# A change to a kernel

A Trainium2 kernel in Tile. Each change is traced through the code before it is run; then its result is given, and at the end why.

## The inputs

The reference program's inputs, by name, type and shape:

~~~text
x: float32 [2, 512, 256]
ctx_1024: float32 [2, 1024, 256]
mask_BxS2_if0: int32 [2, 1024]
g_xattn: float32 [4]
g_ffn: float32 [4]
L0_xattn_Wk: float32 [256, 256]
L0_xattn_bk: float32 [256]
L0_xattn_Wv: float32 [256, 256]
L0_xattn_bv: float32 [256]
L0_xattn_Wq: float32 [256, 256]
L0_xattn_bq: float32 [256]
L0_xattn_Woff: float32 [80, 256]
L0_xattn_boff: float32 [80]
L0_xattn_Wo: float32 [256, 256]
L0_xattn_bo: float32 [256]
L0_ffn_rhs: float32 [256, 256]
L1_xattn_Wq: float32 [16, 256, 8]
L1_xattn_Wk: float32 [16, 256, 8]
L1_xattn_Wv: float32 [16, 256, 8]
L1_xattn_Wo: float32 [128, 256]
L1_ffn_Wg: float32 [256, 8]
L1_ffn_bg: float32 [8]
L1_ffn_W1: float32 [8, 256, 1024]
L1_ffn_W2: float32 [8, 1024, 256]
L2_xattn_Wq: float32 [256, 256]
L2_xattn_bq: float32 [256]
L2_xattn_Wk: float32 [256, 256]
L2_xattn_bk: float32 [256]
L2_xattn_Wv: float32 [256, 256]
L2_xattn_bv: float32 [256]
L2_xattn_Wo: float32 [256, 256]
L2_xattn_bo: float32 [256]
L2_ffn_w1_w: float32 [1024, 256]
L2_ffn_w1_s: float32 [1024]
L2_ffn_w2_w: float32 [1024, 256]
L2_ffn_w2_s: float32 [1024]
L2_ffn_h1_w: float32 [1024, 1024]
L2_ffn_h1_s: float32 [1024]
L2_ffn_h2_w: float32 [1024, 1024]
L2_ffn_h2_s: float32 [1024]
L2_ffn_w3_w: float32 [256, 1024]
L2_ffn_w3_s: float32 [256]
L3_xattn_Wq: float32 [256, 32]
L3_xattn_bq: float32 [32]
L3_xattn_Wk: float32 [256, 32]
L3_xattn_bk: float32 [32]
L3_xattn_Wv: float32 [256, 32]
L3_xattn_bv: float32 [32]
L3_xattn_Wo: float32 [32, 256]
L3_xattn_bo: float32 [256]
L3_ffn_W_r: float32 [256, 256]
L3_ffn_W_k: float32 [256, 256]
L3_ffn_W_v: float32 [256, 256]
L3_ffn_mu_r: float32 [256]
L3_ffn_mu_k: float32 [256]
~~~

## The kernel

This version passes the check below. Parts that the changes do not touch are left out, as marked.

~~~python
from contextlib import ExitStack
import numpy as np
import concourse.bacc as bacc
import concourse.bass as bass
import concourse.tile as tile
from concourse import mybir
from concourse.bass import ts
from concourse.bass_utils import run_bass_kernel_spmd
from concourse.masks import make_identity
from concourse._compat import with_exitstack
# ... lines 11 to 16 stand in the diff
P = 128
B, S, D = 2, 512, 256
M = 1024
T = B * S
NB = T // P
BPB = S // P
DC = D // P
NH0, NK, HD0 = 16, 5, 16
NSMP = NH0 * NK
HID = 1024
HC = HID // P
NE = 8
CAP = 192
HCAP = CAP // 2
LN_EPS = 1e-5
MAGIC = 12582912.0
ROWS = {
    "g": 8, "boff": 80, "bq0": 256, "bo0": 256, "bg": 8,
    "bo2": 256, "w3s": 256, "bo3": 256,
}
COLS = {
    "bk0": 2, "bv0": 2, "bq0": 2, "heads": 64, "bq2": 4, "bk2": 2, "bv2": 2, "bv3": 1, "bk3": 1, "w1s": 8, "w2s": 8, "h1s": 8, "h2s": 8,
    "bq3": 2, "mur": 2, "muk": 2, "ends": 28,
}
def _offsets(sizes):
    at, out = 0, {}
    for name, n in sizes.items():
        out[name] = slice(at, at + n)
        at += n
    return out, at
ROW_AT, NROW = _offsets(ROWS)
COL_AT, NCOL = _offsets(COLS)
def ts_(i, n):
    return slice(i * n, (i + 1) * n)
def _bc(ap, shape):
    return ap.broadcast_to(shape)
class _Net:
    def __init__(self, ctx: ExitStack, tc: tile.TileContext, d, out):
# ... lines 55 to 60 left out
        self.sm = pool("sm", 3)
        self.pss = pool("pss", 2, space=bass.MemoryType.PSUM)
        self.ps1 = pool("ps1", 4, space=bass.MemoryType.PSUM)
        self.dram = pool("dram", 1, space=bass.MemoryType.DRAM)
        self.flip = 0
    def after_layer_0(self):
        self.big = self.ctx.enter_context(self.tc.tile_pool(name="big", bufs=1))
    def wide(self, name):
        return lambda shape: self.big.tile(shape, F32, tag="wide", name=name, bufs=4)
    def copy(self, out, in_):
        self.flip ^= 1
        if self.flip:
            self.nc.scalar.copy(out, in_)
        else:
            self.nc.vector.tensor_copy(out, in_)
    def row(self, name):
        return self.rows[:, ROW_AT[name]]
    def col(self, name):
        return self.cols[:, COL_AT[name]]
    def weight(self, name, k, n, pool, tag, **kw):
        w = pool.tile([P, k // P, n], F32, tag=tag, name=f"w_{name}", **kw)
        self.nc.sync.dma_start(w, self.d[name].rearrange("(c p) n -> p c n", p=P))
        return w
    def setup(self):
# ... lines 85 to 94 left out
        self.ones = self.const.tile([P, P], F32, name="ones")
        nc.vector.memset(self.ones, 1.0)
        self.tg = self.const.tile([P, 8], F32, name="tg")
    def load_context(self, half, b):
        for dc in range(DC):
            at = b * M + half * S
            self.nc.sync.dma_start(
                self.ctxT[:, dc, b, ts(half, S)], self.d["ctxT"][ts(dc, P), at : at + S]
# ... lines 103 to 106 left out
    def statistics(self, blocks=range(NB), in_order=False):
        nc = self.nc
        stay = self.tc.keep_in_program_order if in_order else lambda i: i
        st = self.sm.tile([P, NB, 6], F32, tag="st", name="st")
        mv = self.sm.tile([P, NB, 2], F32, tag="mv", name="mv")
# ... lines 112 to 114 left out
        rs = self.sm.tile([P, NB], F32, tag="rs", name="rs")
# ... lines 116 to 122 left out
        nb = self.sm.tile([P, NB], F32, tag="nb", name="nb")
        at = slice(blocks.start, blocks.stop)
        nc.vector.scalar_tensor_tensor(
            nb[:, at], mean[:, at], -1.0, rs[:, at], ALU.mult, ALU.mult
        )
        return mean, rs, nb
    def normalized(self, n, stats, h=None):
        if h is None:
            h = self.wk.tile([P, D], F32, tag="h", name="h", bufs=2)
        if len(stats) == 2:
            mean, rs = stats
            self.nc.vector.tensor_scalar(
                h, self.x[:, n, :], mean[:, n : n + 1], rs[:, n : n + 1], ALU.subtract, ALU.mult
            )
        else:
            _, rs, nb = stats
            self.nc.scalar.activation(
                h, self.x[:, n, :], AF.Identity, bias=nb[:, n : n + 1], scale=rs[:, n : n + 1]
            )
        return h
    def norm_transposed(self, blocks=range(NB), hT=None, in_order=False):
        stats = self.statistics(blocks, in_order)
        if hT is None:
            hT = self.hp.tile([P, DC, T], F32, tag="hT", name="hT")
        for n2 in range(blocks.start // 2, blocks.stop // 2):
            tp = self.ps1.tile([P, DC, 2, P], F32, tag="one", name="tp")
            for k in range(2):
                h = self.normalized(2 * n2 + k, stats)
                for dc in range(DC):
                    self.nc.tensor.transpose(tp[:, dc, k, :], h[:, ts(dc, P)], self.ident)
            self.copy(hT[:, :, ts(n2, 2 * P)], tp.rearrange("p c k t -> p c (k t)"))
        return hT
    def gated(self, bias, gate):
        t = self.wk.tile([P, D], F32, tag="bias", name="bias", bufs=1)
        self.nc.gpsimd.tensor_scalar(t, bias, self.tg[:, gate : gate + 1], None, ALU.mult)
# ... lines 158 to 161 left out
    def residual(self, n, ps, gate):
        nc = self.nc
        nc.vector.scalar_tensor_tensor(
            self.x[:, n, :], ps, self.tg[:, gate : gate + 1], self.x[:, n, :], ALU.mult, ALU.add
        )
    def project_out(self, n, o, width, w, gate, bank, copy):
# ... lines 168 to 174 left out
        copy(oT[:cp, :ncc, :], tp[:cp, :ncc, :])
        ps = bank(D)
# ... lines 177 to 180 left out
        self.residual(n, ps, gate)
    def sampled_attention(self):
        nc, tc = self.nc, self.tc
        with ExitStack() as ctx:
            lp = ctx.enter_context(tc.tile_pool(name="l0", bufs=1))
            self.ctx0 = lp.tile([P, DC, T], F32, name="ctx0")
            bad = lp.tile([P, 1], I32, name="bad")
            ln = lp.tile([P, 4, B], F32, name="ln")
            hT = self.hp.tile([P, DC, T], F32, tag="hT", name="hT")
            with tc.tile_pool(name="l0w", bufs=1) as wp:
                wq, wo = self.window_attention(lp, wp, hT, ln, bad)
            flag = nc.values_load(bad[0:1, 0:1], min_val=0, max_val=1)
            with tc.If(flag != 0):
                self.gathered_attention(hT, wq, ln)
            for n in range(NB):
                ps = self.ps1.tile([P, D], F32, tag="one", name="pso0")
# ... lines 197 to 202 left out
    def lengths(self, ln, mi):
        nc = self.nc
        mf = self.sm.tile([P, B, M // P], F32, tag="mf", name="mf")
        self.tc.keep_in_program_order(nc.vector.tensor_copy(mf, mi))
        ms = self.sm.tile([P, B], F32, tag="ms", name="ms")
        nc.vector.tensor_reduce(ms, mf, AX.X, ALU.add)
        pm = self.ps1.tile([P, B], F32, tag="one", name="pm")
        nc.tensor.matmul(pm, lhsT=self.ones, rhs=ms, start=True, stop=True)
# ... lines 211 to 216 left out
    def positions(self, lp):
        NS = NB * NSMP
        ii = lp.tile([P, NS], I32, tag="pr", bufs=6, name="ii")
# ... lines 220 to 226 left out
    def projected(self, w, c, b, src, tag="one"):
        ps = self.ps1.tile([P, S], F32, tag="one", name="pkv")
        for dc in range(DC):
            self.nc.tensor.matmul(
                ps, lhsT=w[:, dc, ts(c, P)], rhs=src[dc], start=(dc == 0), stop=(dc == DC - 1)
            )
        return ps
    def window_attention(self, op, lp, hT, ln, bad):
# ... lines 235 to 237 left out
        wq = self.weight("wqT0", D, D, op, "wq")
        wk = self.weight("wkT0", D, D, lp, "wk")
# ... lines 240 to 242 left out
        woff = self.weight("woffT0", D, NSMP, lp, "woff")
        first = ROW_AT["boff"].stop
        nc.sync.dma_start(self.rows[:, :first], self.d["rows"][:first].partition_broadcast(P))
        mask = self.sm.tile([P, B, M // P], I32, tag="mi", name="mi")
        nc.sync.dma_start(mask, self.d["mask"].rearrange("b (p c) -> p b c", p=P))
        warm = self.sm.tile([P, 1], F32, tag="ms", name="warm")
        tc.keep_in_program_order(nc.scalar.activation(warm, self.ones[:, :1], AF.Sqrt))
        self.load_context(0, 1)
        wv = self.weight("wvT0", D, D, lp, "wv")
# ... lines 252 to 256 left out
        ends = self.col("ends").rearrange("p (c b n) -> p c b n", c=DC, b=B)
        rT = self.weight("rhsT", D, D, lp, "rhsT")
        context = self.context_1(lp)
        next(context)
        wo = self.weight("woT0", D, D, op, "wo")
        heads = self.col("heads").rearrange("p (c h) -> p c h", c=DC)
        KW = lp.tile([P, DC, B, 520], F32, name="KW")
        VW = lp.tile([P, DC, B, 520], F32, name="VW")
        def inside(to, w, bias, b, c):
            ps = self.projected(w, c, b, [self.ctxT[:, dc, b, :S] for dc in range(DC)])
            nc.scalar.activation(
                to[:, c, b, 5 : 5 + S], ps, AF.Identity, bias=self.col(bias)[:, c : c + 1]
            )
        def edges(to, w, bias):
            ps = self.ps1.tile([P, DC, B, 7], F32, tag="one", name="edge")
            for c in range(DC):
# ... lines 273 to 277 left out
                for at, n in ((0, 5), (5, 2)):
                    nc.scalar.activation(
                        to[:, c, :, at + (at > 0) * S : at + (at > 0) * S + n],
                        ps[:, c, :, at : at + n], AF.Identity,
                        bias=self.col(bias)[:, c : c + 1],
                    )
        qT = lp.tile([P, DC, T], F32, name="qT0")
        def query(b, c):
            ps = self.projected(wq, c, b, [hT[:, dc, ts(b, S)] for dc in range(DC)])
            nc.scalar.activation(
                qT[:, c, ts(b, S)], ps, AF.Identity, bias=self.col("bq0")[:, c : c + 1]
            )
        self.norm_transposed(range(BPB), hT, in_order=True)
# ... lines 291 to 295 left out
        self.norm_transposed(range(BPB, NB), hT, in_order=True)
        edges(KW, wk, "bk0")
        shift = lp.tile([P, 5], F32, name="shift")
        for j, c in enumerate((2.0, 1.0, 0.0, -1.0, 0.5)):
# ... lines 300 to 311 left out
        A = lp.tile([P, NB, W, NH0], F32, name="A")
        nc.gpsimd.memset(A[:, :, NK:, :], 0.0)
        def between(n):
            for _ in range(n):
                next(context, None)
        def scores(b, sT):
            ps = [self.ps1.tile([P, S], F32, tag="one", name=f"ps0{w4}") for w4 in range(2)]
            for c in range(DC):
                q2 = _bc(qT[:, c, ts(b, S)].unsqueeze(1), [P, 2, S])
                for w4 in range(2):
                    for w2 in range(2):
                        w = 4 * w4 + 2 * w2
                        k = KW[:, c, b, w : w + S]
                        two = bass.AP(
# ... lines 326 to 328 left out
                        nc.vector.tensor_tensor(pr, q2, two, ALU.mult)
                        for i in range(2):
                            r = 32 * (2 * w2 + i)
# ... lines 332 to 336 left out
            for w4 in range(2):
                nc.scalar.copy(sT[:, w4, :], ps[w4])
            yield
        def by_token(sT):
            s = self.pss.tile([P, BPB, 2, 4, 32], F32, tag="sc", name="s0")
# ... lines 342 to 347 left out
        def transposed(b):
            tp = self.ps1.tile([P, BPB, P], F32, tag="one", name="tpA")
# ... lines 350 to 353 left out
            nc.scalar.copy(AT[:, ts(b, S)], tp.rearrange("p k t -> p (k t)"))
        def values(b, pool_adds):
            n = 1 if pool_adds else 2
            acc, due = [], []
            def sums():
                c, odd, pvs = due.pop()
                if odd == 0:
                    acc.append(self.ps1.tile([P, S], F32, tag="one", name="acc"))
# ... lines 362 to 368 left out
                if odd:
                    nc.scalar.copy(self.ctx0[:, c, ts(b, S)], acc[c])
            for c in range(DC):
                for odd in range(2):
                    pw = [self.pss.tile([P, 2, S], F32, tag="sc", name="pw0") for _ in range(2)]
# ... lines 374 to 379 left out
                    if due:
                        sums()
# ... lines 382 to 384 left out
                    for k, pv in enumerate(pvs):
# ... lines 386 to 393 left out
                    due.append((c, odd, pvs))
                    yield
            sums()
# ... lines 397 to 411 left out
        for k, _ in enumerate(scores(0, sT[0])):
# ... lines 413 to 417 left out
        for k, _ in enumerate(scores(1, sT[1])):
# ... lines 419 to 423 left out
        next(first_weights)
# ... lines 425 to 432 left out
        next(of_1)
        nc.vector.tensor_tensor(fine[:, :B], fine[:, :B], fine[:, B:], ALU.mult)
        ps = self.ps1.tile([P, B], F32, tag="one", name="pcnt")
        nc.tensor.matmul(ps, lhsT=self.ones, rhs=fine[:, :B], start=True, stop=True)
        cnt = lp.tile([P, 1], F32, name="cnt")
        nc.vector.tensor_reduce(cnt, ps, AX.X, ALU.add)
# ... lines 439 to 441 left out
        for _ in values(0, True):
            next(of_1, None)
# ... lines 444 to 447 left out
        for k, _ in enumerate(values(1, True)):
# ... lines 449 to 453 left out
    def near_locations(self, lp, b, qT, woff, ln, pos, bp, below, shift, hat, fine):
        nc = self.nc
        N5 = BPB * NSMP
        ps = self.ps1.tile([P, BPB, NSMP], F32, tag="one", name="poff")
# ... lines 458 to 468 left out
        at = slice(b * N5, (b + 1) * N5)
        scale = lambda to, fr: nc.vector.tensor_scalar(
            to, fr, float(M) / float(M - 1), -0.5, ALU.mult, ALU.add
        )
        scale(t, u)
        nc.vector.tensor_tensor(t, t, pos[:, at], ALU.subtract)
# ... lines 475 to 477 left out
        scale(q, q)
        nc.vector.tensor_tensor(q, q, pos[:, at.start : at.start + NSMP], ALU.subtract)
# ... lines 480 to 484 left out
        nc.scalar.activation(h, h, AF.Relu, bias=self.ones[:, 0:1], scale=-1.0)
# ... lines 486 to 490 left out
        nc.vector.tensor_reduce(fine[:, b : b + 1], t, AX.X, ALU.max)
        nc.vector.tensor_scalar(fine[:, b : b + 1], fine[:, b : b + 1], 1.5, None, ALU.is_lt)
        f = fine[:, B + b : B + b + 1]
        nc.vector.tensor_reduce(f, u, AX.X, ALU.max)
        nc.vector.tensor_tensor(f, f, ln[:, 0, b : b + 1], ALU.is_lt)
    def window_weights(self, lp, b, s, hat, A):
# ... lines 497 to 501 left out
        sc, t = new("sc0", N5), new("sc1", N5)
        sw = s.rearrange("p n a w h -> p n (a w) h")
        for j in range(4):
            to = sc if j == 0 else t
            nc.vector.tensor_tensor(
                dims(to), h[j], sw[:, :, j : j + NK, :NH0].rearrange("p n w h -> p n h w"), ALU.mult
            )
            if j:
                nc.vector.tensor_tensor(sc, sc, t, ALU.add)
        by_head = lambda x: x.rearrange("p (g k) -> p g k", k=NK)
        mx = new("mx0", N5 // NK)
        flat = [P, N5 // NK, NK]
        nc.vector.tensor_reduce(mx, by_head(sc), AX.X, ALU.max)
        nc.vector.tensor_tensor(by_head(sc), by_head(sc), _bc(mx.unsqueeze(2), flat), ALU.subtract)
        nc.scalar.activation(sc, sc, AF.Exp, scale=0.5 * HD0**-0.5)
# ... lines 517 to 522 left out
        for j in range(4):
            at = A[:, b * BPB : (b + 1) * BPB, j : j + NK, :].rearrange("p n w h -> p n h w")
# ... lines 525 to 531 left out
    def gathered_attention(self, hT, wq, ln):
        nc, tc = self.nc, self.tc
        with ExitStack() as ctx:
# ... lines 535 to 540 left out
            for b in range(B):
                for j in range(M // P):
                    ps = self.pss.tile([P, 2, 512], F32, tag="sc", name="pkv")
# ... lines 544 to 552 left out
                    kv = lp.tile([P, NH0, 2, 32], F32, tag="kv", bufs=2, name="kv")
# ... lines 554 to 568 left out
                ps = self.ps1.tile([P, D], F32, tag="one", name="pq")
# ... lines 570 to 576 left out
            HB = NH0 // 2
            HS = HB * NK
# ... lines 579 to 596 left out
                tp = self.ps1.tile([P, DC, P], F32, tag="one", name="tpg")
# ... lines 598 to 614 left out
            ps = self.ps1.tile([P, NSMP], F32, tag="one", name="poff")
# ... lines 616 to 658 left out
        for w, at in ((wa, 0.0), (wb, -1.0)):
# ... lines 660 to 672 left out
    def sampled_block(self, l2, g, wa, wb, q, o, HB, HS):
        nc = self.nc
        kv = l2.tile([P, HS, 32], F32, tag="kvi", name="kvi")
# ... lines 676 to 687 left out
        sc = self.sm.tile([P, HB, NK], F32, tag="sc0", name="sc0")
# ... lines 689 to 692 left out
        nc.scalar.activation(sc, sc, AF.Exp, scale=HD0**-0.5)
# ... lines 694 to 722 left out
        tp = self.ps1.tile([P, DC, D], BF16, tag="one", name="tpr")
# ... lines 724 to 729 left out
        ps = self.ps1.tile([P, D], F32, tag="one", name="prs")
# ... lines 731 to 745 left out
        nc.vector.tensor_reduce(la, h4, AX.X, ALU.max, apply_absolute_value=True)
        nc.vector.tensor_scalar(la, la, 1e-12, 1.0 / 127.0, ALU.max, ALU.mult)
        nc.vector.reciprocal(lr, la)
        tp = self.pss.tile([P, BPB, DC, P], BF16, tag="sc", name="tpq")
# ... lines 750 to 757 left out
        ps = self.pss.tile([P, BPB, D], F32, tag="sc", name="pi8")
# ... lines 759 to 787 left out
    def keys(self, name, w, c, n, HD, bias, staged):
        nc = self.nc
        heads = slice(c * P // HD, c * P // HD + n // HD)
        for b in range(B):
            for t in range(M // 512):
                ps = self.ps1.tile([P, 512], F32, tag="one", name="pk")
# ... lines 794 to 806 left out
                at = b * M + t * 512
# ... lines 808 to 812 left out
                ps = self.ps1.tile([P, n], F32, tag="one", name="pv")
# ... lines 814 to 825 left out
    def context_1(self, lp):
# ... lines 827 to 830 left out
        v1 = [lp.tile([P, 512], F32, name=f"v1st{k}") for k in range(2)]
# ... lines 832 to 836 left out
        def to(b, j, ps):
# ... lines 838 to 842 left out
            at = ts(b * (M // P) + j, P)
# ... lines 844 to 847 left out
    def context_2(self):
# ... lines 849 to 852 left out
        V = [self.big.tile([P, M // P, 512], F32, tag=f"v{b}", name=f"V{b}") for b in range(B)]
        own = [self.own_columns(v.rearrange("p j c -> p (j c)"), 16) for v in V]
        def to(b, j, ps):
            nc.scalar.copy(own[b][:, ts(j, 16), :], ps.rearrange("p (h f) -> p h f", f=16))
        def keys():
            wk3 = self.weight("wk3", D, 32, self.wk, "wproj")
            for c in range(2):
                yield from self.keys("l2", wk, c, P, 16, "bk2", staged)
            yield from self.keys("l3", wk3, 0, 32, 4, "bk3", staged)
        return V, self.by_key(wv, D, to), keys()
    def loaded_keys(self, name, H, HD):
        nc = self.nc
        KT = []
        for g in range(H // 4):
            k = self.wide("KT")([P, B, M])
            nc.gpsimd.memset(k, 0.0)
            for h in range(4):
                nc.sync.dma_start(
                    k[32 * h : 32 * h + HD + 1].rearrange("r b m -> r (b m)"),
                    self.kd[name][4 * g + h],
                )
            KT.append(k)
        return KT
    def loaded_values(self, name, H):
        V = []
        for b in range(B):
            v = self.big.tile([P, M // P, H * 32], F32, tag=f"v{b}", name=f"V{b}")
            self.nc.sync.dma_start(
                v, self.vd[name][ts(b, M)].rearrange("(j p) c -> p j c", p=P)
            )
            V.append(v)
        return V
    def attention(
        self, name, KT, V, H, HD, scale, gate, before, bq=None, bv=None, bo=None, aside=None
    ):
# ... lines 888 to 892 left out
        wq = self.weight(f"{name}_wq", D, G * P, self.wk, "wproj")
# ... lines 894 to 897 left out
        banks = [self.ps1.tile([P, S], F32, tag="one", name=f"bank{k}") for k in range(4)]
        turn = iter(range(1 << 20))
        def bank(n):
            return banks[next(turn) % 4][:, :n]
        hT = self.hp.tile([P, DC, T], F32, tag="hT", name="hT")
        QT = self.big.tile([P, G, T], F32, tag="q", name="QT")
        def queries(b):
            stats = self.statistics(range(b * BPB, (b + 1) * BPB))
            yield
            for n2 in range(b * BPB // 2, (b + 1) * BPB // 2):
                tp = bank(S).rearrange("p (c k t) -> p c k t", c=DC, k=2)
                for k in range(2):
                    h = self.normalized(2 * n2 + k, stats)
                    for dc in range(DC):
                        nc.tensor.transpose(tp[:, dc, k, :], h[:, ts(dc, P)], self.ident)
                nc.scalar.copy(hT[:, :, ts(n2, 2 * P)], tp.rearrange("p c k t -> p c (k t)"))
                yield
            for c in range(G):
                ps = bank(S)
                for dc in range(DC):
                    nc.tensor.matmul(
                        ps, lhsT=wq[:, dc, ts(c, P)], rhs=hT[:, dc, ts(b, S)],
                        start=(dc == 0), stop=(dc == DC - 1),
                    )
                if bq is not None:
                    nc.scalar.activation(
                        QT[:, c, ts(b, S)], ps, AF.Identity, bias=self.col(bq)[:, c : c + 1]
                    )
                else:
                    nc.scalar.copy(QT[:, c, ts(b, S)], ps)
# ... lines 928 to 931 left out
        for _ in first:
            next(second, None)
# ... lines 934 to 937 left out
        if bo is not None:
            ps = bank(D)
            for c in range(nch):
                t = self.wk.tile([P, P], F32, tag="qt", name="bvb")
                nc.vector.tensor_scalar(
                    t[:rows], self.ones[:rows], self.col(bv)[:rows, c : c + 1], None, ALU.mult
# ... lines 944 to 949 left out
            bias = self.gated(t, gate)
            self.add_bias(bias, 0)
        nms = [
            self.sm.tile([P, BPB, 4, 32], F32, tag=f"nms{k}", name=f"nms{k}", bufs=1)
# ... lines 954 to 958 left out
        N = len(groups)
# ... lines 960 to 962 left out
        part, augmented, later, out = {}, {}, [], {}
        def largest(u, ring=False):
# ... lines 965 to 967 left out
            if s == 0:
                part[n] = self.sm.tile([P, BPB, 2, 4], F32, tag="part", name="part", bufs=2)
            if ring:
                sc = [bank(512), bank(512)]
            else:
                both = self.pss.tile([P, 2, 512], F32, tag="sc", name="scores")
                sc = [both[:, 0, :], both[:, 1, :]]
            for i in range(2):
                r = 32 * (2 * pair + i)
                nc.tensor.matmul(
                    sc[i], lhsT=QT[r : r + 32, g, (b * BPB + k) * P : (b * BPB + k + 1) * P],
                    rhs=KT[g][r : r + 32, b, ts(half, 512)], start=True, stop=True,
                )
            to = part[n][:, k, half, 2 * pair : 2 * pair + 2]
            if ring:
                for i in range(2):
                    nc.vector.tensor_reduce(to[:, i : i + 1], sc[i], AX.X, ALU.max, negate=True)
            else:
                nc.vector.tensor_reduce(to, both, AX.X, ALU.max, negate=True)
        def augment(n):
            b, g = groups[n]
            nm = nms[n % 2]
            nc.vector.tensor_tensor(
                nm[:, :, :, HD], part[n][:, :, 0, :], part[n][:, :, 1, :], ALU.min
# ... lines 992 to 1000 left out
        def exponentials(n, j, e, sT):
# ... lines 1002 to 1008 left out
            for h, t in sT.items():
                nc.scalar.activation(e[:, h, :], t, AF.Exp, scale=scale)
        def values(n, j, e, at_end):
# ... lines 1012 to 1018 left out
            if j == 0:
                part["oT"] = self.big.tile([P, S], F32, tag="avT", name="avT", bufs=2)
                (nc.vector.tensor_copy if at_end else nc.scalar.copy)(part["oT"], po)
            elif at_end:
                nc.vector.tensor_tensor(part["oT"], part["oT"], po, ALU.add)
            else:
                t = self.big.tile([P, S], F32, tag="avj", name="avj", bufs=2)
                nc.scalar.copy(t, po)
                nc.gpsimd.tensor_tensor(part["oT"], part["oT"], t, ALU.add)
        def divided(n):
            b, g = groups[n]
            oT = part["oT"]
            if g == 0:
                out[b] = self.big.tile([P, BPB, HV], F32, tag="o4", name="o4", bufs=2)
# ... lines 1033 to 1037 left out
            rc = self.sm.tile([P, BPB, 4], F32, tag="rc", name="rc", bufs=2)
# ... lines 1039 to 1047 left out
        def finished(b, k):
            copy = self.copy if b else nc.vector.tensor_copy
            self.project_out(b * BPB + k, out[b][:, k, :], HV, wo, gate, bank, copy)
# ... lines 1051 to 1057 left out
        def up_to(u, lead=False):
            nonlocal ahead
            while ahead < min(u, N * NU):
                largest(ahead, lead and ahead // 2 % 2 == 1)
                ahead += 1
                if ahead % NU == 0:
                    later.append([2, augment, ahead // NU - 1])
                yield
        for k, _ in enumerate(up_to(LEAD, True)):
            run_later()
            if k % 2:
                next(second, None)
# ... lines 1070 to 1076 left out
        for n in range(N):
            b, g = groups[n]
            for j in range(NU // 2):
                at_end = ahead >= N * NU
                if at_end and not started:
                    started = True
                    for k in range(BPB):
                        later.append([2 + 3 * k, finished, 0, k])
                e = self.big.tile([P, 4, S], F32, tag="e", name="e", bufs=4)
                if at_end:
                    run_later()
                    sT = {h: bank(S) for h in range(2)}
                    both = self.pss.tile([P, 2, S], F32, tag="sc", name="sT")
# ... lines 1090 to 1097 left out
                later.append([LAG, values, n, j, e, at_end])
            later.append([LAG + 2, divided, n])
            if b and g == G - 1:
                warm = self.sm.tile([P, 1], F32, tag="ms", name="warm")
                self.tc.keep_in_program_order(
                    nc.scalar.activation(warm, self.ones[:, :1], AF.Sqrt)
                )
                for k in range(BPB):
                    later.append([LAG + 3, finished, b, k])
        while later:
            run_later()
    def moe_ffn(self, gate):
        nc, d = self.nc, self.d
        wg = self.weight("wg", D, NE, self.sm, "wg", bufs=1)
        def load(e):
            w1 = self.wide("w1e")([P, DC, HID])
            nc.sync.dma_start(w1, d["W1"][e].rearrange("(c p) n -> p c n", p=P))
            w2 = self.wide("w2e")([P, HC, D])
            nc.sync.dma_start(w2, d["W2"][e].rearrange("(c p) n -> p c n", p=P))
            return w1, w2
        ws = {e: load(e) for e in range(2)}
        V, values, keys = self.context_2()
        for _ in range(3):
            next(values)
        stats = self.statistics()
        rows = self.big.tile([P, NB, D], F32, tag="q", name="rows_h")
        hT = self.hp.tile([P, DC, T], F32, tag="hT", name="hT")
        for n2 in range(NB // 2):
            tp = self.ps1.tile([P, DC, 2, P], F32, tag="one", name="tp")
            for k in range(2):
                n = 2 * n2 + k
                nc.vector.tensor_scalar(
                    rows[:, n, :], self.x[:, n, :], stats[0][:, n : n + 1], stats[1][:, n : n + 1],
                    ALU.subtract, ALU.mult,
# ... lines 1132 to 1134 left out
            self.copy(hT[:, :, ts(n2, 2 * P)], tp.rearrange("p c k t -> p c (k t)"))
        p, dest, some, many = self.gates(gate, hT, wg, values)
        sent = []
        for n in range(NB):
            sent.append(
# ... lines 1140 to 1146 left out
            for other in sent[:-1]:
                self.tc.declare_no_dep(sent[-1].ins, other.ins, reason="rows to different places")
        xes = {}
        def fetch(e, eng):
            xes[e] = self.big.tile([HCAP, 2, D], F32, tag="avT", name="xe", bufs=2)
# ... lines 1152 to 1166 left out
        flag = nc.values_load(many[0:1, 0:1], min_val=0, max_val=1)
        with self.tc.If(flag != 0):
            self.all_experts(hT, p)
        def arrive(e):
            xe = xes[e]
            tp = self.ps1.tile([P, DC, 2, HCAP], F32, tag="one", name="tpx")
# ... lines 1173 to 1178 left out
            self.copy(xeT, tp.rearrange("p c t s -> p c (t s)"))
            return xeT
        def hidden(xeT, w1):
            h1 = self.big.tile([P, HC, CAP], F32, tag="e", name="h1", bufs=4)
            for fp in range(HC // 4):
                ps = self.pss.tile([P, 2, 2, 256], F32, tag="sc", name="ph1")
                for k in range(4):
                    for dc in range(DC):
                        nc.tensor.matmul(
                            ps[:, k // 2, k % 2, :CAP], lhsT=w1[:, dc, ts(4 * fp + k, P)],
                            rhs=xeT[:, dc, :], start=(dc == 0), stop=(dc == DC - 1),
                        )
                for k2 in range(2):
                    to, fr = h1[:, 4 * fp + 2 * k2 : 4 * fp + 2 * k2 + 2, :], ps[:, k2, :, :CAP]
                    if k2:
                        nc.vector.tensor_scalar(to, fr, 0.0, None, ALU.max)
                    else:
                        nc.scalar.activation(to, fr, AF.Relu)
            return h1
        def leave(e, h1, w2):
            for t in range(2):
                ps = self.ps1.tile([HCAP, D], F32, tag="one", name="py")
                for fc in range(HC):
                    nc.tensor.matmul(
                        ps, lhsT=h1[:, fc, ts(t, HCAP)], rhs=w2[:, fc, :],
                        start=(fc == 0), stop=(fc == HC - 1),
                    )
                y = self.big.tile([HCAP, D], F32, tag="avj", name="ye", bufs=2)
                self.copy(y, ps)
                nc.scalar.dma_start(self.yg[e * CAP + t * HCAP : e * CAP + (t + 1) * HCAP], y)
        before = None
        for e in range(NE):
# ... lines 1211 to 1213 left out
            h1 = hidden(xeT, ws[e][0])
            if before is not None:
                leave(*before)
            before = (e, h1, ws[e][1])
            if e + 1 < NE and e + 1 not in ws:
                ws[e + 1] = load(e + 1)
        leave(*before)
        KT = self.loaded_keys("l2", 16, 16)
        def rest(blocks, bank):
            y = self.big.tile([P, BPB, D], F32, tag="e", name="yn", bufs=4)
            for k, n in enumerate(blocks):
# ... lines 1225 to 1230 left out
            for k, n in enumerate(blocks):
# ... lines 1232 to 1236 left out
        return KT, V, rest
    def gates(self, gate, hT, wg, other):
        nc = self.nc
        ps = self.ps1.tile([P, NB, NE], F32, tag="one", name="plg")
        for n in range(NB):
            for dc in range(DC):
                nc.tensor.matmul(
                    ps[:, n, :], lhsT=hT[:, dc, ts(n, P)], rhs=wg[:, dc, :],
                    start=(dc == 0), stop=(dc == DC - 1),
                )
        for _ in range(6):
            next(other)
        sh = [P, NB, NE]
        new = lambda k, shape, dt=F32: self.sm.tile(shape, dt, tag=f"gt{k}", name=f"gt{k}", bufs=1)
        p, r, q = new(0, sh), new(1, [P, NB]), new(2, sh)
        nc.vector.tensor_tensor(p, ps, _bc(self.row("bg").unsqueeze(1), sh), ALU.add)
        nc.vector.tensor_reduce(r, p, AX.X, ALU.max)
        nc.vector.tensor_tensor(p, p, _bc(r.unsqueeze(2), sh), ALU.subtract)
        nc.scalar.activation(p, p, AF.Exp)
        nc.vector.tensor_reduce(r, p, AX.X, ALU.add)
# ... lines 1257 to 1259 left out
        nc.vector.tensor_reduce(r, p, AX.X, ALU.max)
        nc.vector.tensor_tensor(q, p, _bc(r.unsqueeze(2), sh), ALU.is_equal)
        nc.vector.tensor_tensor(q, q, _bc(rk.unsqueeze(1), sh), ALU.mult)
        nc.vector.tensor_reduce(r, q, AX.X, ALU.max)
# ... lines 1264 to 1269 left out
        flat = lambda t: t.rearrange("p n e -> p (n e)")
        pr = self.ps1.tile([P, NB, NE], F32, tag="one", name="prk")
        nc.tensor.matmul(flat(pr), lhsT=self.upper, rhs=flat(q), start=True, stop=False)
        nc.tensor.matmul(flat(pr), lhsT=self.ones, rhs=flat(qc[:, :NB, :]), start=False, stop=True)
        pd = self.ps1.tile([P, NB + 1, NE], F32, tag="one", name="pd")
        nc.tensor.matmul(flat(pd[:, :NB, :]), lhsT=self.ones, rhs=flat(p), start=True, stop=True)
        nc.tensor.matmul(pd[:, NB, :], lhsT=self.ones, rhs=qc[:, NB, :], start=True, stop=True)
        for _ in range(2):
            next(other)
        t, own, home = new(6, sh), new(7, [P, NB]), new(8, [P, NB])
        nc.vector.tensor_tensor(t, q, pr, ALU.mult)
        nc.vector.tensor_reduce(own, t, AX.X, ALU.add)
        nc.vector.tensor_tensor(t, q, _bc(self.first.unsqueeze(1), sh), ALU.mult)
        nc.vector.tensor_reduce(home, t, AX.X, ALU.add)
        nc.vector.tensor_tensor(home, home, own, ALU.add)
        nc.vector.tensor_scalar(own, own, float(CAP), None, ALU.is_ge)
        t2, dest = new(9, [P, NB]), new(10, [P, NB], I32)
        nc.vector.tensor_tensor(t2, self.behind, home, ALU.subtract)
        nc.vector.tensor_tensor(t2, t2, own, ALU.mult)
        nc.vector.tensor_tensor(dest, home, t2, ALU.add)
        dn, some, mx = new(4, [P, NE]), new(11, [P, NB]), new(12, [P, 1])
        few, many = new(13, [P, 1]), new(14, [P, 1], I32)
        nc.vector.tensor_reduce(mx, pd[:, NB, :], AX.X, ALU.max)
        nc.vector.tensor_scalar(few, mx, float(CAP), None, ALU.is_le)
        nc.vector.tensor_scalar(many, mx, float(CAP), None, ALU.is_gt)
        nc.vector.tensor_reduce(dn, pd[:, :NB, :].rearrange("p n e -> p e n"), AX.X, ALU.add)
# ... lines 1296 to 1298 left out
        nc.vector.tensor_scalar(p, p, float(T), self.tg[:, gate : gate + 1], ALU.mult, ALU.mult)
        nc.vector.tensor_reduce(some, p, AX.X, ALU.add)
        nc.vector.tensor_scalar(some, some, few, None, ALU.mult)
        return p, dest, some, many
    def prepare_routing(self):
# ... lines 1304 to 1308 left out
        for to, k in ((self.xg[: NE * CAP], NE * CAP // P), (self.yg[NE * CAP :], T // P)):
            nc.sync.dma_start(
                to.rearrange("(k p) f -> p k f", p=P), _bc(zero.unsqueeze(1), [P, k, D])
# ... lines 1312 to 1316 left out
        for to, n, step, base, by in (
            (self.rank, NE, -1, NE, 0), (self.first, NE, CAP, 0, 0), (self.behind, NB, P, NE * CAP, 1)
        ):
            i = self.sm.tile([P, 8], I32, tag="ri", name="ri", bufs=1)
            nc.gpsimd.iota(i, pattern=[[step, n]], base=base, channel_multiplier=by)
            nc.vector.tensor_copy(to, i)
        self.upper = self.const.tile([P, P], F32, name="upper")
        nc.gpsimd.memset(self.upper, 1.0)
        nc.gpsimd.affine_select(
            out=self.upper, in_=self.upper, pattern=[[1, P]], compare_op=ALU.is_gt, fill=0.0,
            base=0, channel_multiplier=-1,
        )
    def all_experts(self, hT, p):
        nc, d = self.nc, self.d
        for e in range(NE):
            w1 = self.big.tile([P, DC, HID], F32, tag="e", name="w1a", bufs=4)
            nc.sync.dma_start(w1, d["W1"][e].rearrange("(c p) n -> p c n", p=P))
            w2 = self.big.tile([P, HC, D], F32, tag="e", name="w2a", bufs=4)
            nc.sync.dma_start(w2, d["W2"][e].rearrange("(c p) n -> p c n", p=P))
            for t in range(2):
                h1 = [
                    self.big.tile([P, HC // 2, 512], F32, tag="e", name=f"h1{k}", bufs=4)
                    for k in range(2)
                ]
                for fc in range(HC):
                    ps = self.ps1.tile([P, 512], F32, tag="one", name="ph1")
                    for dc in range(DC):
                        nc.tensor.matmul(
                            ps, lhsT=w1[:, dc, ts(fc, P)], rhs=hT[:, dc, ts(t, 512)],
                            start=(dc == 0), stop=(dc == DC - 1),
                        )
                    nc.scalar.activation(h1[fc // 4][:, fc % 4, :], ps, AF.Relu)
                for n in range(t * BPB, (t + 1) * BPB):
                    ps = self.ps1.tile([P, D], F32, tag="one", name="py")
                    for fc in range(HC):
                        nc.tensor.matmul(
                            ps, lhsT=h1[fc // 4][:, fc % 4, ts(n % BPB, P)], rhs=w2[:, fc, :],
                            start=(fc == 0), stop=(fc == HC - 1),
                        )
                    nc.vector.scalar_tensor_tensor(
# ... lines 1357 to 1433 stand in the diff
        wr = self.weight("wrT", D, D, self.big, "wide", bufs=4)
        wkk = self.weight("wkT", D, D, self.big, "wide", bufs=4)
        wv = self.weight("wvT", D, D, self.big, "wide", bufs=4)
        om = self.sm.tile([P, 2 * DC], F32, tag="om", name="om", bufs=1)
        self.tc.keep_in_program_order(
            nc.vector.tensor_scalar(om[:, :DC], self.col("mur"), -1.0, 1.0, ALU.mult, ALU.add)
        )
        nc.vector.tensor_scalar(om[:, DC:], self.col("muk"), -1.0, 1.0, ALU.mult, ALU.add)
        hT = self.norm_transposed()
        mixed = []
        for i, (mu, tag) in enumerate((("mur", "v0"), ("muk", "v1"))):
            m = self.big.tile([P, DC, B, S], F32, tag=tag, name=f"mix_{mu}")
            for dc in range(DC):
                h = hT[:, dc, :].rearrange("p (b s) -> p b s", b=B)
                nc.vector.memset(m[:, dc, :, 0:1], 0.0)
                nc.vector.tensor_scalar(
                    m[:, dc, :, 1:], h[:, :, : S - 1], om[:, i * DC + dc : i * DC + dc + 1], None,
                    ALU.mult,
                )
                nc.vector.scalar_tensor_tensor(
                    m[:, dc], h, self.col(mu)[:, dc : dc + 1], m[:, dc], ALU.mult, ALU.add
                )
            mixed.append(m.rearrange("p c b s -> p c (b s)"))
        xr, xk = mixed
        kT = self.big.tile([P, DC, T], F32, tag="q", name="kact")
        for ec in range(DC):
            ps = self.pss.tile([P, T], F32, tag="sc", name="pkm")
            for dc in range(DC):
                for t in range(2):
                    nc.tensor.matmul(
                        ps[:, ts(t, 512)], lhsT=wkk[:, dc, ts(ec, P)], rhs=xk[:, dc, ts(t, 512)],
                        start=(dc == 0), stop=(dc == DC - 1),
                    )
            rl = self.big.tile([P, T], F32, tag="o4", name="rl", bufs=2)
            nc.scalar.activation(rl, ps, AF.Relu)
            nc.vector.tensor_tensor(kT[:, ec, :], rl, rl, ALU.mult)
        for n in range(NB):
            pr = self.ps1.tile([P, D], F32, tag="one", name="pr3")
            pv = self.ps1.tile([P, D], F32, tag="one", name="pv3")
            for ps, a, w in ((pr, xr, wr), (pv, kT, wv)):
                for dc in range(DC):
                    nc.tensor.matmul(
                        ps, lhsT=a[:, dc, ts(n, P)], rhs=w[:, dc, :],
                        start=(dc == 0), stop=(dc == DC - 1),
                    )
            sg = self.wk.tile([P, D], F32, tag="res", name="sg")
            nc.scalar.activation(sg, pr, AF.Sigmoid)
            nc.vector.tensor_tensor(sg, sg, pv, ALU.mult)
            self.residual(n, sg, gate)
            done(n)
    def run(self):
        ov = self.out.rearrange("(n p) f -> p n f", p=P)
        self.setup()
        self.sampled_attention()
        self.after_layer_0()
        kv = self.loaded_keys("l1", 16, 8), self.loaded_values("l1", 16)
        self.attention(
            "l1", *kv, 16, 8, D**-0.5, 1, lambda blocks, bank: self.int8_ffn(4, blocks),
            aside=self.prepare_routing,
# ... lines 1493 to 1500 stand in the diff
            7, lambda n: self.nc.sync.dma_start(ov[:, n, :], self.x[:, n, :])
        )
@with_exitstack
def flamingo_kernel(ctx: ExitStack, tc: tile.TileContext, d, out):
    _Net(ctx, tc, d, out).run()
def _by_32(w, heads):
    hd = w.shape[-1] // heads
    out = np.zeros((*w.shape[:-1], heads, 32), w.dtype)
    out[..., :hd] = w.reshape(*w.shape[:-1], heads, hd)
    return out.reshape(*w.shape[:-1], heads * 32)
def _layout(i):
    i = {k: np.asarray(v) for k, v in i.items()}
    by_head = lambda w: w.transpose(1, 0, 2).reshape(D, -1)
    pair = lambda k, v: np.stack(
        [k.reshape(*k.shape[:-1], 16, 16), v.reshape(*v.shape[:-1], 16, 16)], axis=-2
    ).reshape(*k.shape[:-1], 512)
    d = {
        "x": i["x"].reshape(T, D),
        "ctxT": i["ctx_1024"].transpose(2, 0, 1).reshape(D, B * M),
        "mask": i["mask_BxS2_if0"],
        "wkvT0": pair(i["L0_xattn_Wk"].T, i["L0_xattn_Wv"].T),
        "wkT0": i["L0_xattn_Wk"].T,
        "wvT0": i["L0_xattn_Wv"].T,
        "wqT0": i["L0_xattn_Wq"].T,
        "woffT0": i["L0_xattn_Woff"].T,
        "woT0": i["L0_xattn_Wo"].T,
        "rhsT": i["L0_ffn_rhs"].T,
        "l1_wq": _by_32(by_head(i["L1_xattn_Wq"]), 16),
        "wk1": by_head(i["L1_xattn_Wk"]),
        "wk2": i["L2_xattn_Wk"],
# ... lines 1531 to 1537 left out
        "w1T": i["L2_ffn_w1_w"].T,
        "w2T": i["L2_ffn_w2_w"].T,
        "h1T": i["L2_ffn_h1_w"].T,
        "h2T": i["L2_ffn_h2_w"].T,
# ... lines 1542 to 1546 left out
    for name, heads in (("l2", 16), ("l3", 8)):
# ... lines 1548 to 1557 left out
    cols = {
# ... lines 1559 to 1561 left out
        "w1s": i["L2_ffn_w1_s"], "w2s": i["L2_ffn_w2_s"],
        "h1s": i["L2_ffn_h1_s"], "h2s": i["L2_ffn_h2_s"],
# ... lines 1564 to 1570 left out
    at = [*range(M - 5, M), S, S + 1]
    ends = d["ctxT"].reshape(DC, P, B, M)[..., at]
# ... lines 1573 to 1594 left out
~~~

## The check

Each version is built for the chip and then run in the instruction-level simulator with its race detector on. The run must end, and the outputs must be finite and agree with the reference within bounds. A version can fail by a data race, a semaphore race, a deadlock, NaN or inf, wrong values, a read of memory that it has not written, or a refusal by the build. The simulator fills memory that was never written with NaN and refuses most reads of bytes that still belong to an earlier tile. Tile gives a tile its slot at its first write; tiles of one tag take their slots in the order in which the code first writes them, while other ready work may be reordered; a deadlock over slots is found when the kernel is built.

## Change 1, to the kernel above

~~~diff
--- before.py
+++ after.py
@@ -11,6 +11,7 @@
 F32 = mybir.dt.float32
 I32 = mybir.dt.int32
 BF16 = mybir.dt.bfloat16
+U16 = mybir.dt.uint16
 AF = mybir.ActivationFunctionType
 ALU = mybir.AluOpType
 AX = mybir.AxisListType
@@ -1357,77 +1358,149 @@
                         self.x[:, n, :], ps, p[:, n, e : e + 1], self.x[:, n, :],
                         ALU.mult, ALU.add,
                     )
-    def ternary_ffn(self, gate):
-        nc = self.nc
-        w1 = self.weight("w1T", D, HID, self.big, "wide", bufs=4)
-        w2 = self.weight("w2T", D, HID, self.big, "wide", bufs=4)
+    def ternary_ffn(self, gate, loads):
+        nc, d = self.nc, self.d
+        w12 = self.big.tile([P, 2, DC, HID], F32, tag="v0", name="w12")
+        for k in range(2):
+            nc.sync.dma_start(w12[:, k], d[f"w{k + 1}T"].rearrange("(c p) n -> p c n", p=P))
+        NW = 2 + 2 * HC
+        low = self.sm.tile([P, NW], F32, tag="low", name="low", bufs=1)
+        seen = iter(range(NW))
+        def upper(w):
+            k = next(seen)
+            flat = w.rearrange("p c n -> p (c n)").bitcast(U16)
+            nc.vector.tensor_reduce(
+                low[:, k : k + 1], flat.rearrange("p (n two) -> p n two", two=2)[:, :, 0],
+                AX.X, ALU.max,
+            )
+            return w.bitcast(BF16).rearrange("p c (n two) -> p c n two", two=2)[:, :, :, 1]
+        def split(g, to, r):
+            hi, mid, lo = to
+            nc.scalar.copy(hi, g)
+            nc.vector.tensor_tensor(r, g, hi, ALU.subtract)
+            nc.scalar.copy(mid, r)
+            nc.vector.tensor_tensor(lo, r, mid, ALU.subtract)
         hT = self.norm_transposed()
-        def pairs(name):
-            t = [
-                self.big.tile([P, 2, T], F32, tag="e", name=f"{name}{k}", bufs=4)
-                for k in range(HC // 2)
-            ]
-            return lambda c, at: t[c // 2][:, c % 2, at]
-        def halves(name):
-            t = [self.big.tile([P, HC, 512], F32, tag=f"v{k}", name=f"{name}{k}") for k in range(2)]
-            return lambda c, at: t[at.start // 512][:, c, at.start % 512 : at.start % 512 + at.stop - at.start]
-        h1 = pairs("hid1")
+        parts = self.big.tile([P, 3, DC, T], BF16, tag="v1", name="hTs")
+        for n2 in range(NB // 2):
+            at = ts(n2, 2 * P)
+            r = self.big.tile([P, DC, 2 * P], F32, tag="avj", name="rest", bufs=2)
+            split(hT[:, :, at], [parts[:, i, :, at] for i in range(3)], r)
+        def stored(tags, name):
+            tiles = []
+            for i, part in enumerate(tags):
+                tiles.append([])
+                for k, (tag, bufs, n) in enumerate(part):
+                    t = self.big.tile([P, n, T], BF16, tag=tag, name=f"{name}{i}{k}", bufs=bufs)
+                    tiles[-1] += [t[:, c] for c in range(n)]
+            return lambda i, c, at: tiles[i][c][:, at]
+        e2 = [("e", 4, HC // 2)] * 2
+        h1 = stored((e2, e2, [("q", 1, HC)]), "hid1")
+        def product(ps, w, oc, src, chunks):
+            for c in range(chunks):
+                for i in range(3):
+                    for t in range(2):
+                        nc.tensor.matmul(
+                            ps[:, ts(t, 512)], lhsT=w[:, c, ts(oc, P)], rhs=src(i, c, ts_(t, 512)),
+                            start=(c == 0 and i == 0), stop=(c == chunks - 1 and i == 2),
+                        )
+        def keep(dst, oc, at, make):
+            g = self.big.tile([P, 512], F32, tag="avT", name="g", bufs=2)
+            make(g)
+            r = self.big.tile([P, 512], F32, tag="avj", name="rest", bufs=2)
+            split(g, [dst(i, oc, at) for i in range(3)], r)
+        w1, w2 = upper(w12[:, 0]), upper(w12[:, 1])
         for oc in range(HC):
             pa = self.pss.tile([P, T], F32, tag="sc", name="pa")
             pb = self.pss.tile([P, T], F32, tag="sc", name="pb")
             for ps, w in ((pa, w1), (pb, w2)):
-                for dc in range(DC):
-                    for t in range(2):
-                        nc.tensor.matmul(
-                            ps[:, ts(t, 512)], lhsT=w[:, dc, ts(oc, P)], rhs=hT[:, dc, ts(t, 512)],
-                            start=(dc == 0), stop=(dc == DC - 1),
-                        )
-            si = self.big.tile([P, T], F32, tag="o4", name="si", bufs=2)
+                product(ps, w, oc, lambda i, c, at: parts[:, i, c, at], DC)
+            si = self.wide("si")([P, T])
             nc.scalar.activation(si, pa, AF.Silu, scale=self.col("w1s")[:, oc : oc + 1])
             for t in range(2):
-                nc.vector.scalar_tensor_tensor(
-                    h1(oc, ts_(t, 512)), pb[:, ts(t, 512)], self.col("w2s")[:, oc : oc + 1],
-                    si[:, ts(t, 512)], ALU.mult, ALU.mult,
-                )
-        h2 = halves("hid2")
-        self.gelu_layer("h1T", "h1s", h1, h2)
-        h3 = pairs("hid3")
-        self.gelu_layer("h2T", "h2s", h2, h3)
+                at = ts_(t, 512)
+                keep(h1, oc, at, lambda g: nc.vector.scalar_tensor_tensor(
+                    g, pb[:, at], self.col("w2s")[:, oc : oc + 1], si[:, at], ALU.mult, ALU.mult,
+                ))
+        def gelu_layer(name, scale, src, done):
+            for oc in range(HC):
+                w = self.big.tile([P, HC, P], F32, tag="o4", name="wg_h", bufs=2)
+                nc.sync.dma_start(w, d[name][:, ts(oc, P)].rearrange("(c p) n -> p c n", p=P))
+                ps = self.pss.tile([P, T], F32, tag="sc", name="pg")
+                product(ps, upper(w), 0, src, HC)
+                for t in range(2):
+                    at = ts_(t, 512)
+                    done(oc, at, lambda g: nc.scalar.activation(
+                        g, ps[:, at], AF.Gelu, scale=self.col(scale)[:, oc : oc + 1]
+                    ))
+        h2 = stored(
+            ([("v0", 1, HC)], [("v1", 1, HC)], [("wide", 4, HC // 2)] * 2), "hid2"
+        )
+        gelu_layer("h1T", "h1s", h1, lambda oc, at, make: keep(h2, oc, at, make))
+        h3 = [
+            self.big.tile([P, 2, T], F32, tag="e", name=f"hid3{k}", bufs=4) for k in range(HC // 2)
+        ]
+        gelu_layer("h2T", "h2s", h2, lambda oc, at, make: make(h3[oc // 2][:, oc % 2, at]))
+        most = self.sm.tile([P, 1], F32, tag="most", name="most", bufs=1)
+        nc.vector.tensor_reduce(most, low, AX.X, ALU.max)
+        sums = self.ps1.tile([P, 1], F32, tag="one", name="psl")
+        nc.tensor.matmul(sums, lhsT=self.ones, rhs=most, start=True, stop=True)
+        more = self.sm.tile([P, 1], I32, tag="more", name="more", bufs=1)
+        nc.vector.tensor_scalar(more, sums, 0.0, None, ALU.is_gt)
         w3 = self.weight("w3T", HID, D, self.big, "wide", bufs=4)
+        loaded = loads()
+        flag = nc.values_load(more[0:1, 0:1], min_val=0, max_val=1)
+        with self.tc.If(flag != 0):
+            self.any_weights(hT, h3)
         def rest(blocks, bank):
             for n in blocks:
                 ps = bank(D)
                 for c in range(HC):
                     nc.tensor.matmul(
-                        ps, lhsT=h3(c, ts_(n, P)), rhs=w3[:, c, :],
+                        ps, lhsT=h3[c // 2][:, c % 2, ts(n, P)], rhs=w3[:, c, :],
                         start=(c == 0), stop=(c == HC - 1),
                     )
                 t = self.wk.tile([P, D], F32, tag="res", name="tw3")
                 nc.vector.tensor_tensor(t, ps, self.row("w3s"), ALU.mult)
                 self.residual(n, t, gate)
                 yield
-        return rest
-    def gelu_layer(self, name, scale, src, dst):
-        nc = self.nc
-        OW = 2 * P
-        for og in range(HID // OW):
-            w = self.wide("wg_h")([P, HC, OW])
-            nc.sync.dma_start(
-                w, self.d[name][:, ts(og, OW)].rearrange("(c p) n -> p c n", p=P)
-            )
-            for k in range(2):
-                oc = 2 * og + k
-                ps = self.pss.tile([P, T], F32, tag="sc", name="pg")
-                for c in range(HC):
-                    for t in range(2):
-                        nc.tensor.matmul(
-                            ps[:, ts(t, 512)], lhsT=w[:, c, ts(k, P)], rhs=src(c, ts_(t, 512)),
-                            start=(c == 0), stop=(c == HC - 1),
-                        )
-                for t in range(2):
+        return loaded, rest
+    def any_weights(self, hT, h3):
+        nc, d = self.nc, self.d
+        N = 2 * P
+        def load(name, chunks, oc, tag):
+            w = self.big.tile([P, chunks, P], F32, tag=tag, name="wf", bufs=2)
+            nc.sync.dma_start(w, d[name][:, ts(oc, P)].rearrange("(c p) n -> p c n", p=P))
+            return w
+        def product(w, src, chunks):
+            ps = self.ps1.tile([P, N], F32, tag="one", name="pf")
+            for c in range(chunks):
+                nc.tensor.matmul(
+                    ps, lhsT=w[:, c, :], rhs=src(c), start=(c == 0), stop=(c == chunks - 1)
+                )
+            return ps
+        for k in range(T // N):
+            at = ts_(k, N)
+            f1 = self.wide("f1")([P, HC, N])
+            for oc in range(HC):
+                pa, pb = (
+                    product(load(f"w{i}T", DC, oc, "avT"), lambda c: hT[:, c, at], DC)
+                    for i in (1, 2)
+                )
+                si = self.big.tile([P, N], F32, tag="avj", name="sif", bufs=2)
+                nc.scalar.activation(si, pa, AF.Silu, scale=self.col("w1s")[:, oc : oc + 1])
+                nc.vector.scalar_tensor_tensor(
+                    f1[:, oc, :], pb, self.col("w2s")[:, oc : oc + 1], si, ALU.mult, ALU.mult
+                )
+            f2 = self.big.tile([P, HC, N], F32, tag="q", name="f2")
+            for name, scale, src, dst in (
+                ("h1T", "h1s", lambda c: f1[:, c, :], lambda oc: f2[:, oc, :]),
+                ("h2T", "h2s", lambda c: f2[:, c, :], lambda oc: h3[oc // 2][:, oc % 2, at]),
+            ):
+                for oc in range(HC):
+                    ps = product(load(name, HC, oc, "o4"), src, HC)
                     nc.scalar.activation(
-                        dst(oc, ts_(t, 512)), ps[:, ts(t, 512)], AF.Gelu,
-                        scale=self.col(scale)[:, oc : oc + 1],
+                        dst(oc), ps, AF.Gelu, scale=self.col(scale)[:, oc : oc + 1]
                     )
     def channel_mix_ffn(self, gate, done):
         nc = self.nc
@@ -1493,8 +1566,9 @@
         )
         *kv, rest = self.moe_ffn(5)
         self.attention("l2", *kv, 16, 16, 0.25, 2, rest, "bq2", "bv2", "bo2")
-        rest = self.ternary_ffn(6)
-        kv = self.loaded_keys("l3", 8, 4), self.loaded_values("l3", 8)
+        kv, rest = self.ternary_ffn(
+            6, lambda: (self.loaded_keys("l3", 8, 4), self.loaded_values("l3", 8))
+        )
         scale = float(np.float32(1.0) / np.sqrt(np.float32(32.0)))
         self.attention("l3", *kv, 8, 4, scale, 3, rest, "bq3", "bv3", "bo3")
         self.channel_mix_ffn(
~~~

### Trace

1. Hunks.
- Hunk 1 adds `U16`.
- Hunk 2, `ternary_ffn`: `w12` [P,2,2,1024] f32 in tag "v0"; `low` in `sm`; `upper` makes u16 and bf16 views of f32 weights; `split` makes three bf16 parts. `parts` sits in "v1", `h1` in "e" (4 tiles) and "q", `h2` in "v0", "v1" and "wide" (2 tiles), `h3` in "e". Scratch uses "avT", "avj", "o4", and `si` moves to "wide". A flag comes through `ps1`, then `loads()`, then `tc.If`.
- Hunk 2, `any_weights` replaces `gelu_layer`: an f32 fallback using "wide", "avT", "avj", "q", "o4" and "one".
- Hunk 3: the l3 key and value loads move inside `ternary_ffn`.

2. Does any tag grow? Bytes per partition:
- `w12` 2·2·1024·4 = 16384 and `h2` [8,1024] bf16 = 16384. "v0" already held [8,512] f32 = 16384.
- `parts` 3·2·1024·2 = 12288, in "v1" of 16384.
- "e" tiles [4,1024] bf16 = 8192, equal to `e` [4,512] f32.
- `h1` in "q": 16384. `QT` for l2 is [G,1024] f32, and G is set in lines left out. With four heads to 128 partitions, as in `loaded_keys`, G = 4 and `QT` is 16384.
- `r` [2,256] and [512] f32 = 2048, equal to `avj` [P,S]. `g` 2048 equals `avT`. Fallback `wf` [2,128] f32 is 1024.
- "o4" weight [8,128] f32 = 4096, equal to the old `si` [P,T].
- "wide": `h2` tiles, `f1` and `w3` are 8192 each, equal to `KT`.
- New in `sm`: 72 + 4 + 4 bytes. Growth is negligible.

3. Are the operands legal? `flat[:, :, 0]` is u16, step 2, 2048 elements, read by VectorE. Values below 65536 are exact in fp32. The bf16 view `[..., 1]` starts 2 bytes into each word, which meets the element-size alignment the Trainium skill ("SBUF — State Buffer") states. As `lhsT` it has 128 columns at step 2, and both matmul operands are bf16 with f32 PSUM output. Taking index 1 as the high half assumes little-endian words, and index 0 is the half reduced into `low`. `w12[:, 0]` is contiguous over (c n), so the merge is valid.

4. Is `low` fully written? NW = 2 + 16 = 18. `upper` runs twice for `w12`, then 8 times per `gelu_layer`, so k = 0..17. `nc.vector.tensor_reduce(most, low, AX.X, ALU.max)` follows the 18th call.

5. PSUM accumulation. `product` writes `ps[:, ts(t, 512)]` of a [P,1024] f32 tile, so t = 0 and t = 1 are different banks.
- For c=0, i=0 both banks get `start=True`.
- The middle trip c=1, i=1 accumulates.
- The last trip (c = chunks−1, i=2) stops.

Each bank sees one start, so no open group loses its bits. `pa` and `pb` take the two "sc" slots, and oc=1 waits for Silu and both `keep` calls of oc=0, which need nothing later.

6. Precision. `hi` is bf16(g), `r = g − hi` is f32, `mid` is bf16(r), and `lo = r − mid` is rounded to bf16: about 24 mantissa bits. The weights are exact in bf16 when their low halves are 0. Otherwise `most` > 0 somewhere, `sums` > 0, `more` = 1, and the f32 fallback overwrites all of `h3` (k = 0..3, oc = 0..7). Either branch yields near-f32 values. The bf16 outputs come from a subtract and a copy, not from a reduction.

7. Slot order in the first layer.
- `w12` waits for l2's `V0`, and `parts` for `V1`. Both are read only in the l2 attention.
- `h1` parts 0 and 1 take all four "e" slots: `hid100` and `hid110` are first written at oc=0, `hid101` and `hid111` at oc=4. `hid120` takes "q" after `QT`.
- `keep` trip 0 takes `g` and `r` slot 0, trip 1 slot 1, and trip 2 waits for trip 0's `lo` subtract, which is earlier in the code.
- The lambdas run inside `keep` at once, so `oc`, `at` and `pb` are current.

8. First gelu layer. `hid200` in "v0" (one slot) is first written at oc=0. Its predecessor `w12` is last read by the oc=7 matmuls of step 7, through views of the same tile. `hid210` follows `parts` likewise. `hid220` (oc=0) and `hid221` (oc=4) follow the eight `si` tiles, all consumed before. The reads `src(i, c, …)` with c = 0..7 index `tiles[i]`, of length 4+4 or 8, all written in both halves of T.

9. Second gelu layer. `h3[0]` is first written at oc=0 and needs an "e" slot. The four `h1` tiles were last read by the oc=7 matmuls of the first gelu layer, so all four free up. `h3[1..3]` follow at oc = 2, 4, 6.

10. Loads before the branch. `w3` takes a "wide" slot, then `loaded_keys("l3", 8, 4)` takes H // 4 = 2 more. With `hid220` and `hid221` live that is five tiles for four slots. The second `KT` memset waits for a `hid22*` release, which depends on matmuls earlier in the code and on "o4" loads earlier on the sync queue. The `V` loads into "v0" and "v1" wait for `hid200` and `hid210` the same way. No cycle forms.

11. Does the `If` body have slots? At entry "wide" holds `w3`, `KT0` and `KT1`, all read after the block. That leaves one free slot of four for `f1`.
- k=0: `f1` takes it, and its last reader is the "h1T" product at oc=7.
- k=1..3: each `f1` reuses it after that release.
- "q" is free since `hid120`. `f2` of trip k+1 is first written after the "h2T" products of trip k.
- "avT" holds two `wf` per oc, released by their matmuls. `pa` and `pb` use two of four "one" slots.
- "e" is full with `h3`, and the body allocates none there.
- `hT` stays live, since the body reads it, and "hT" is not allocated again before the block ends.

The generator for `pa, pb` is unpacked at once, so `at` and `oc` are current.

12. The flag. `more` is written by `tensor_scalar(more, sums, 0.0, None, ALU.is_gt)` on all partitions before `values_load(more[0:1, 0:1])`, and `is_gt` gives 0 or 1. `sums` is released before l3's four `banks`.

13. The l3 attention. `rest` reads `h3[c // 2][:, c % 2, ts(n, P)]`, the same bytes as before. The call to `before` lies in lines left out. The `e` tiles need `h3` released, the same dependency as the old `pairs("hid3")` in tag "e".

14. Weighing. No fault follows from the printed lines. The riskiest access is the strided bf16 `lhsT` view of f32 weights; a wrong truncation is closed by `with self.tc.If(flag != 0): self.any_weights(hT, h3)`. The tightest resource is "wide" inside the branch, with exactly one slot left. A build refusal of the stepped weight view or the u16 reduce remains possible, then a slot deadlock around the `If`. The forecast is a pass.

Verdict before the run: it passes the check (chance of passing: 72 in 100).

### Result

The version deadlocked.

~~~text
DeadlockException: Deadlock detected!
Tile mix_mur_13095 (needed by I-13096, InstMemset from kernel.py::1521) is waiting for a slot of tag 'v0' of pool 'big' (bufs=1); all of that tag's slots are held by V0_10759.
Tile mix_muk_13102 (needed by I-13103, InstMemset from kernel.py::1521) is waiting for a slot of tag 'v1' of pool 'big' (bufs=1); all of that tag's slots are held by V1_10761.
Tile f1_10778 (needed by I-10777, BassTileConditionalBlock from kernel.py::1453) is waiting for a slot of tag 'wide' of pool 'big' (bufs=4); only 3 of that tag's slots are held (by KT_10747, KT_10753, w_w3T_10745), but this control-flow block can't start until as many are free as its body uses.
If the tiles on a line above must be live at the same time, raise bufs= for their tag or give some of them another tag.
  line 1665, in kernel: with tile.TileContext(nc) as tc:
~~~

## Trying a fix

The third `Tile` line of the message is the root: `f1` needs tag `wide` (bufs=4), `w_w3` and two `KT` tiles hold 3 slots, and the block cannot start until as many are free as its body uses. Those three are read after the block by `rest` and the l3 attention, so only one slot can be free. The added line `f1 = self.wide("f1")([P, HC, N])` stands inside `for k in range(T // N)`, so the body makes 4 tiles. Trace step 11 counted their reuse as one slot; the refusal shows that the requirement exceeds one. `V0` and `V1` stay held because l3 cannot run, so `mix_mur` and `mix_muk` wait too. A repair must lower the body's use to one. Hoisting the tile does this and leaves the early loads in place.

~~~diff
--- before.py
+++ after.py
@@ -1480,7 +1480,7 @@
                 )
             return ps
+        f1 = self.wide("f1")([P, HC, N])
         for k in range(T // N):
             at = ts_(k, N)
-            f1 = self.wide("f1")([P, HC, N])
             for oc in range(HC):
                 pa, pb = (
~~~

One `f1` tile of 8192 bytes serves all four trips, and each later write waits for the h1T product that read the same bytes. The body then uses one `wide` slot, and 4 minus 3 is one. Tags `q`, `avT`, `avj`, `o4` and `one` have no tile that must outlive the block, so their full counts can become free. The remaining risk is a fault hidden behind the deadlock, such as the stepped bf16 weight view. A pass is likely. Chance of passing: 85 in 100.

The patched version passed the check.

The run confirms that one `f1` tile lets the block start; it does not show whether the branch executed, and the version was not run on a chip. The patch cures the fault and gives up nothing, as only one slot was free for `f1` anyway. The cause's "A repair must lower the body's use to one" is too strong: moving `w3` and `loads()` below the block would have freed three slots, but given up the early loads.

## Why change 1 failed

The deciding rule comes from the message: a control-flow block needs all the slots that the tiles allocated in its body use to be free before it starts. Here `any_weights` made 1024 / 256 = 4 tiles named `f1`. The message gives no number for the body's demand; it is likely four.

Before the change these lines were safe because `ternary_ffn` held no `tc.If`. Each "wide" tile waited alone for its slot, and the key tiles were loaded with no block ahead of their readers.

One tile for all trips is enough because each trip writes all of `f1` before reading it, and the writes wait for the reads of the trip before. `f2` stays in the loop on "q" and passes, likely because the demand is capped at a tag's slots.

On a chip. The build stops while the instructions are being ordered, so no program exists and nothing reaches a chip.

The trace in hindsight. Step 11 reached the place and closed it wrongly. Its count of three held "wide" slots and one free was right. The false line is "k=1..3: each `f1` reuses it after that release." It assumed, without checking, that slots inside an `If` body are handed out tile by tile as in straight-line code. The printed code showed what to question: `self.wide("f1")` in a loop of four trips, against one free slot. That the block cannot start until the slots that the tiles allocated in its body use are free came only with the message, which does not say how they are counted.

Step 14 repeated the error with "No fault follows from the printed lines", although it named "wide" as the tightest resource. It ranked the deadlock behind a refusal of the weight view, yet the patched version keeps those views and passes. Step 3's "2048 elements" holds for `w12` only; the gelu weights have 1024.

To carry over. When a change adds a `tc.If` whose body allocates tiles of a tag that is partly held by tiles read after the block, count the `tile()` calls the body makes for that tag, loop trips included, against the slots that can be free at entry. The count likely stops at the tag's `bufs`: the patched body makes many more `wf` tiles on "avT" than its two slots, and it passes. Do not assume that successive tiles in the body will take turns in one free slot.
